# A change to a kernel

A Trainium2 kernel in raw Bass. Each change is traced through the code before it is run; then its result is given, and at the end why.

## The inputs

From the reference program:

~~~python
kernel_name = 'mk_cond_resid_d4_seqx_r8_0c6b38'
~~~

The reference program's inputs, by name, type and shape:

~~~text
x: float32 [32, 32, 256]
itok_B_0_7: int32 [32]
fside_8xS_0: float32 [8, 32]
itok_B_1_198: int32 [32]
itok_Bx257_0_4111: int32 [32, 257]
itok_B_37_3939: int32 [32]
itok_B_0_6: int32 [32]
L0_cond_weights: float32 [8, 32, 32]
L1_cond_weights: float32 [200, 32, 32]
L2_cond_Wq: float32 [256, 256]
L2_cond_Wk: float32 [128, 256]
L2_cond_Wv: float32 [128, 256]
L2_cond_Wo: float32 [256, 256]
L2_cond_q_norm_scale: float32 [32]
L2_cond_k_norm_scale: float32 [32]
L2_cond_k_blocks: float32 [4112, 4, 16, 32]
L2_cond_v_blocks: float32 [4112, 4, 16, 32]
L3_cond_W: float32 [256, 256]
L3_cond_A: float32 [8, 16, 256]
L3_cond_Bm: float32 [8, 256, 16]
L3_cond_scalings: float32 [8]
~~~

## The kernel

This version passes the check below. Parts that the changes do not touch are left out, as marked.

~~~python
import concourse.bass as bass
from concourse import mybir
from contextlib import ExitStack
import numpy as np
B, T, D = 32, 32, 256
TOK = B * T
NT = TOK // 128
BT = 128 // T
S0, S1 = 8, 200
H, G, HD = 8, 4, 32
BLK, WIN, NBLK = 16, 128, 257
NPOOL = 16 * NBLK
NSLOT = (WIN - 1 + T + BLK - 2) // BLK + 1
NKEY = NSLOT * BLK
HK = NKEY // 2
BR = 128 // NSLOT
RT = (B + BR - 1) // BR
RP = [min(BR, B - j * BR) * NSLOT for j in range(RT)]
NR = B * NSLOT
NA, RANK = 8, 16
SCALE = 256.0 ** -0.5
EPS = 1e-6
BIG = float(2.0 ** 100)
MAGIC = 1.5 * 2.0 ** 23
TWO_PI_HI = 6.28125
TWO_PI_LO = float(2 * np.pi - 6.28125)
PI_SAFE = 3.1415925
COLS_A = [("batch_in_tile", BT), ("channel", 1), ("read_batch", RT * B), ("slot", RT), ("read_row", RT),
          ("write_batch", B), ("half", 1), ("write_row", 1), ("offset", 8), ("code", 1), ("adapter", 1),
          ("index", 1), ("group_parity", 2), ("inv_freq", 16), ("half_sign", 32), ("subject", 2), ("same_channel", 32), ("other_parity", 2)]
COLS_B = [("ident", 128), ("iota", 128), ("later", 128), ("distance", NKEY), ("same_token", 128)]
def columns(table):
    at, out = 0, {}
    for name, n in table:
        out[name] = (at, at + n)
        at += n
    return out, at
AT_A, WA = columns(COLS_A)
AT_B, WB = columns(COLS_B)
def constants():
    p = np.arange(128)
    v = {}
    v["batch_in_tile"] = (p[:, None] // T == np.arange(BT)[None]).astype(np.float32)
# ... lines 44 to 59 left out
    v["half_sign"] = np.repeat(np.where(np.arange(32) < 16, 1.0, -1.0)[None], 128, 0)
    v["subject"] = p[:, None] // 32 + 4 * np.arange(2)[None]
    v["same_channel"] = (p[:, None] % 32) == np.arange(32)[None]
    v["other_parity"] = np.where((p // 64)[:, None] == np.arange(2)[None], 0.0, -100000.0)
    v["ident"] = p[:, None] == p[None]
    v["iota"] = np.repeat(p[None], 128, 0)
    v["later"] = (p[None] > p[:, None]) & (p[None] // 64 == p[:, None] // 64)
    c = np.arange(NKEY)
    v["distance"] = (c % NSLOT * BLK + c // NSLOT)[None] - (p % T)[:, None]
    v["same_token"] = (p[:, None] % T) == (p[None] % T)
    a = np.concatenate([v[n].astype(np.float32) for n, _ in COLS_A], 1)
    b = np.concatenate([v[n].astype(np.float32) for n, _ in COLS_B], 1)
    return np.ascontiguousarray(a), np.ascontiguousarray(b)
def build(nc, x, index_rows, fside, table, w0, w1, wqkvT_in, woT_in, norm_scales, kblocks, vblocks, w3T_in,
          aT_in, bT_in, scaling_rows, const_a, const_b, out):
    f32, bf16, i32 = mybir.dt.float32, mybir.dt.bfloat16, mybir.dt.int32
    ALU, ACT, AX = mybir.AluOpType, mybir.ActivationFunctionType, mybir.AxisListType
    x_rows = x.rearrange("(n b) t d -> (b t) n d", b=BT)
    out_rows = out.rearrange("(n b) t d -> (b t) n d", b=BT)
# ... lines 79 to 83 left out
    with ctx:
        def sb(name, shape, dt=f32):
            return ctx.enter_context(nc.sbuf_tensor(name, shape, dt))
        def sem(name):
            return ctx.enter_context(nc.semaphore(name))
        ca = sb("ca", [128, WA])
        cb = sb("cb", [128, WB])
        def A_(name):
            return ca[:, AT_A[name][0]:AT_A[name][1]]
        def B_(name):
            return cb[:, AT_B[name][0]:AT_B[name][1]]
        ident = B_("ident")
        spread = sb("spread", [128, BT, 128], bf16)
        vec_i = sb("vec_i", [128, 4, B], i32)
        vec = sb("vec", [128, 4, B])
        tokv = sb("tokv", [128, 4, NT])
        idx1f = sb("idx1f", [128, NT])
        idx1 = sb("idx1", [128, NT], i32)
        rkv = sb("rkv", [128, 4, RT])
        ridx = sb("ridx", [128, RT], i32)
        rblk_i = sb("rblk_i", [128, RT], i32)
        rblk = sb("rblk", [128, RT])
# ... lines 106 to 115 left out
        bias_all = sb("bias_all", [128, NT, BT])
        bias = sb("bias", [128, NT])
        tok = sb("tok", [128, 6, NT])
        pos = sb("pos", [128, 2 * NT])
        trig = sb("trig", [128, 2, 2 * NT, 16])
        nscale = sb("nscale", [128, 2, HD])
        nsign = sb("nsign", [128, 2, HD])
        rope_c = sb("rope_c", [128, 2 * NT, HD])
        rope_s = sb("rope_s", [128, 2 * NT, HD])
        dist = sb("dist", [128, 2, NKEY])
        maskb = sb("maskb", [128, NT, NKEY], bf16)
        fside_sb = sb("fside_sb", [S0, BT, HD])
        scal = sb("scal", [128, 1])
        amask = sb("amask", [128, B])
        w0_sb = sb("w0_sb", [128, 2, 32])
        subj = sb("subj", [128, 2, B])
        wg = sb("wg", [128, NT, 32])
        xs = sb("xs", [128, NT, D])
        kz = sb("kz", [128, RT, BLK * 128])
        early = kz[:, :, :].rearrange("p j n -> p (j n)")
        bd = early[:, 0:2048].rearrange("p (m n q) -> p m n q", m=2, n=NT)
        wqkvT = sb("wqkvT", [128, 2, 512])
        w3T = sb("w3T", [128, 2, D])
# ... lines 139 to 151 left out
        OH = sb("OH", [128, BLK, NR])
        KT = sb("KT", [128, B, NKEY])
        VT = sb("VT", [128, B, NKEY])
# ... lines 155 to 159 left out
        def squares(n, count):
            return (sq_a, sq_b)[n // (NT // 2)][:, n % (NT // 2):n % (NT // 2) + count, :]
# ... lines 162 to 164 left out
        ohb = OH[:, :, :].rearrange("p o r -> p (o r)").bitcast(bf16).rearrange("p (o r k) -> p o r k", o=BLK, k=2)
        rrow = vflat[:, 3456:3456 + NR]
        rtmp = eq[:, 0:RT * B].rearrange("p (j b) -> p j b", j=RT)
        pick4 = eq[:, 512:640].rearrange("p (v n b) -> p v n b", v=4, b=BT)
        pick0 = vflat[:, 3584:5632].rearrange("p (k n) -> p k n", k=2)
        turn = vflat[:, 3840:4352].rearrange("p (k n i) -> p k n i", k=2, n=2 * NT)
        red = vflat[:, 4352:4864].rearrange("p (k n i) -> p k n i", k=2, n=2 * NT)
        ang = vflat[:, 4864:5120].rearrange("p (n i) -> p n i", n=2 * NT)
        vz, kzc = kz, vraw
        NQB = 4
        QB = early[:, 0:NQB * 1024].rearrange("p (k b g q) -> p k b g q", k=NQB, b=BT, g=2)
        kflat = kraw[:, :, :].rearrange("p j n -> p (j n)")
        def carve(at, n):
            return kflat[:, at:at + n], at + n
        P_, at = carve(0, 3 * 2 * NKEY)
        P = P_.rearrange("p (k g c) -> p k g c", k=3, g=2)
        PT_, at = carve(at, 2 * 512)
        PT = PT_.rearrange("p (k n) -> p k n", k=2)
        V2_, at = carve(at, 4 * 256)
        V2 = V2_.rearrange("p (k n) -> p k n", k=4)
        QT_, at = carve(at, B * 2 * T)
        QT = QT_.rearrange("p (b q) -> p b q", b=B)
# ... lines 187 to 192 left out
        nmax = sb("nmax", [128, B, 2])
        rsum = sb("rsum", [128, B, 2])
        rinv = sb("rinv", [128, B, 2])
        bank = [ctx.enter_context(nc.psum_tensor(f"bank{i}", [128, 512], f32)) for i in range(8)]
# ... lines 197 to 218 left out
        v_mask = sem("v_mask")
        v_blk = sem("v_blk")
        v_oh = sem("v_oh")
        v_keep = sem("v_keep")
        v_x1 = sem("v_x1")
        v_x2 = sem("v_x2")
        v_zread = sem("v_zread")
        v_sums = sem("v_sums")
        v_mid = sem("v_mid")
        v_dist = sem("v_dist")
        v_rope = sem("v_rope")
        v_max = sem("v_max")
        v_v2 = sem("v_v2")
        v_norm = sem("v_norm")
        v_x3 = sem("v_x3")
        v_xam = sem("v_xam")
        v_fin = sem("v_fin")
        v_chain = sem("v_chain")
        g_ones = sem("g_ones")
        v_live = sem("v_live")
        a_oh = sem("a_oh")
        p_hit = sem("p_hit")
        s_wo = sem("s_wo")
        g_zk = sem("g_zk")
        g_zv = sem("g_zv")
        g_qb = sem("g_qb")
        a_ot = sem("a_ot")
        a_x3t = sem("a_x3t")
        a_same = sem("a_same")
        a_trig = sem("a_trig")
        a_wrow = sem("a_wrow")
        a_xt = sem("a_xt")
        a_sq = sem("a_sq")
        a_root = sem("a_root")
        a_z = sem("a_z")
        a_dist = sem("a_dist")
        a_qt = sem("a_qt")
        a_t1 = sem("a_t1")
        a_exp = sem("a_exp")
        a_pt = sem("a_pt")
        p_pick = sem("p_pick")
# ... lines 260 to 269 left out
        p_pt = sem("p_pt")
# ... lines 271 to 275 left out
        PICK_BANK = [0, 1]
        L0_BANK = [3, 4]
        L1_BANK = [5, 6]
        XT_BANK = [7, 2]
        Z_BANK = [4, 5, 6]
        QT_BANK = [0, 1]
        T1_BANK = [2, 3, 7, 4, 5, 6]
        S_BANK = [0, 1, 2]
        PT_BANK = [3, 4]
        V2_BANK, O_BANK, TAIL_BANK = 5, 6, 7
        NT1 = 2 * BLK
        HITS = {0: range(0, 4), 1: range(4, 8), 2: range(8, 12), 3: range(12, 16)}
        def t1_dst(k):
            return (VT if k < BLK else KT)[:, :, NSLOT * (k % BLK):NSLOT * (k % BLK) + NSLOT]
        def t1_src(k):
            return bank[T1_BANK[k % 6]][:, 0:NR].rearrange("p (b s) -> p b s", b=B)
        OH_DVE = 12
        def clear_args(dst, raw, j):
            r = RP[j]
            return (dst[0:r, j, :].rearrange("p (o g d) -> p g o d", g=G, o=BLK),
                    raw[0:r, j, :].rearrange("p (g o d) -> p g o d", g=G, o=BLK),
                    keep[0:r, j, :].unsqueeze(1).unsqueeze(3).broadcast_to([r, G, BLK, HD]))
        block = ctx.enter_context(nc.Block())
        @block.sync
        def _(sp):
            sp.dma_start(vec_i[:, :, :], index_rows.partition_broadcast(128)).then_inc(s_vec, 16)
            sp.dma_start(ca[:, :], const_a).then_inc(s_ca, 16)
            sp.dma_start(w0_sb[:, :, :], w0.rearrange("(k s) c d -> (s c) k d", k=2)).then_inc(s_w0, 16)
            sp.dma_start(fside_sb[:, :, :], fside.rearrange("s (a d) -> s a d", a=1).broadcast_to([S0, BT, HD]))\
                .then_inc(s_w0, 16)
            sp.dma_start(xs[:, 0:4, :], x_rows[:, 0:4, :]).then_inc(s_x[0], 16)
            sp.dma_start(xs[:, 4:8, :], x_rows[:, 4:8, :]).then_inc(s_x[1], 16)
            sp.dma_start(cb[:, :], const_b).then_inc(s_cb, 16)
            sp.dma_start(wqkvT[:, :, :], wqkvT_in).then_inc(s_wqkv, 16)
            sp.dma_start(nscale[:, :, :], norm_scales.partition_broadcast(128)).then_inc(s_small, 16)
            sp.dma_start(scal[:, :], scaling_rows).then_inc(s_small, 16)
            sp.dma_start(w3T[:, :, :], w3T_in).then_inc(s_w3, 16)
            sp.dma_start(abT[:, 0:256].rearrange("p (c n) -> p c n", c=2), aT_in).then_inc(s_w3, 16)
            sp.dma_start(abT[:, 256:512], bT_in).then_inc(s_w3, 16)
            sp.wait_ge(g_zk, RT)
            sp.dma_start(woT[:, :, :], woT_in).then_inc(s_wo, 16)
            for n in range(NT):
                sp.wait_ge(v_fin, n + 1)
                sp.dma_start(out_rows[:, n, :], xs[:, n, :]).then_inc(s_out, 16)
            sp.wait_ge(s_out, 16 * NT)
        @block.gpsimd
        def _(pool):
            pool.memset(eps[:, :], HD * EPS).then_inc(g_ones, 1)
            pool.memset(ones_b[:, :], 1.0).then_inc(g_ones, 1)
            def gather(dst, src, idx, done):
                pool.indirect_dma_start(out=dst, out_offset=None, in_=src,
                                        in_offset=bass.IndirectOffsetOnAxis(ap=idx, axis=0)).then_inc(done, 16)
            pool.wait_ge(v_idx1, 1)
            for n in range(NT):
                gather(wg[:, n, :], w1_rows, idx1[:, n:n + 1], s_g1)
            pool.wait_ge(v_idxt, 1)
            for j in range(RT):
                gather(rblk_i[0:RP[j], j:j + 1], table_rows, ridx[0:RP[j], j:j + 1], s_rt)
            for j in range(2):
                gather(wtab_i[:, j:j + 1], table_rows, widx[:, j:j + 1], s_wt)
            pool.wait_ge(s_rt, 16 * RT)
            for j in range(RT):
                gather(kraw[0:RP[j], j, :], k_rows, rblk_i[0:RP[j], j:j + 1], s_k)
            for j in range(RT):
                gather(vraw[0:RP[j], j, :], v_rows, rblk_i[0:RP[j], j:j + 1], s_v)
            pool.wait_ge(v_keep, 1)
            for raw, dst, landed, done in ((vraw, vz, s_v, g_zv), (kraw, kzc, s_k, g_zk)):
                pool.wait_ge(landed, 16 * RT)
                if dst is kzc:
                    pool.wait_ge(g_zv, RT)
                for j in range(RT):
                    pool.tensor_tensor(*clear_args(dst, raw, j), ALU.mult).then_inc(done, 1)
            pool.wait_ge(p_t1, BLK)
            pool.wait_ge(a_qt, NT)
            for n in range(NT):
                if n >= NQB:
                    pool.wait_ge(p_s, BT * (n - NQB + 1))
                for g in range(G):
                    src = QT[:, BT * n:BT * n + BT, :]
                    pool.tensor_tensor(QB[:, n % NQB, :, g // 2, 64 * (g % 2):64 * (g % 2) + 64], src,
                                       A_("batch_in_tile")[:, g:g + 1].unsqueeze(2).broadcast_to([128, BT, 2 * T]),
                                       ALU.mult).then_inc(g_qb, 1)
        @block.scalar
        def _(act):
            act.wait_ge(s_ca, 16)
            act.wait_ge(s_cb, 16)
            for b in range(BT):
                nc.scalar.activation(spread[:, b, :], B_("same_token"), ACT.Copy,
                                     scale=A_("batch_in_tile")[:, b:b + 1]).then_inc(a_same, 1)
            act.wait_ge(p_idx, 1)
            for h in range(2):
                nc.scalar.activation(wrow[:, 512 * h:512 * h + 512], bank[h][:, :], ACT.Copy).then_inc(a_wrow, 1)
            nc.scalar.activation(rrow, bank[3][:, 0:NR], ACT.Copy).then_inc(a_wrow, 1)
            for n in range(NT):
                act.wait_ge(p_xt, n + 1)
                nc.scalar.activation(xT[:, :, 128 * n:128 * n + 128],
                                     bank[XT_BANK[n % 2]][:, 0:256].rearrange("p (c t) -> p c t", c=2),
                                     ACT.Copy).then_inc(a_xt, 1)
                nc.scalar.activation(xTo[:, :, :, BT * n:BT * n + BT, :].rearrange("p c o b i -> p c o (b i)"),
                                     bank[XT_BANK[n % 2]][:, 256:512].rearrange("p (c o e) -> p c o e", c=2, o=BLK),
                                     ACT.Copy).then_inc(a_xt, 1)
            act.wait_ge(v_live, 1)
            for o in range(OH_DVE, BLK):
                nc.scalar.activation(OH[:, o, :], rrow, ACT.Square, bias=wlive16[:, o:o + 1], scale=-1.0)\
                    .then_inc(a_oh, 1)
            for o in range(OH_DVE, BLK):
                act.wait_ge(a_oh, o - OH_DVE + 1)
                nc.scalar.activation(OH[:, o, :], OH[:, o, :], ACT.Relu, bias=1.0, scale=-1.0).then_inc(a_oh, 1)
            act.wait_ge(v_angles, 1)
            nc.scalar.activation(trig[:, :, :, :], red[:, :, :, :], ACT.Sin).then_inc(a_trig, 1)
            def queries_out(n):
                act.wait_ge(p_qt, n + 1)
                src = bank[QT_BANK[n % 2]][:, 0:256].rearrange("p (h b t) -> p b h t", h=2, b=BT)
                dst = QT[:, BT * n:BT * n + BT, :].rearrange("p b (h t) -> p b h t", h=2)
                nc.scalar.activation(dst, src, ACT.Copy).then_inc(a_qt, 1)
            def root(m):
                act.wait_ge(v_sums, m + 1)
                nc.scalar.activation(ss[:, 1, 2 * m:2 * m + 2, :], ss[:, 0, 2 * m:2 * m + 2, :], ACT.Sqrt,
                                     bias=eps[:, 0:1]).then_inc(a_root, 1)
            act.wait_ge(g_ones, 2)
            for n in range(NT):
                if n >= 4 and n % 2 == 0:
                    root(n // 2 - 2)
                act.wait_ge(p_z, n + 1)
                z = bank[Z_BANK[n % 3]]
                nc.scalar.activation(squares(n, 1), z[:, 0:384].unsqueeze(1), ACT.Square).then_inc(a_sq, 1)
                nc.scalar.activation(qr[:, n, :], z[:, 0:256], ACT.Copy).then_inc(a_z, 1)
                nc.scalar.activation(new[:, n, :, :], z[:, 256:512].rearrange("p (k q) -> p k q", k=2), ACT.Copy)\
                    .then_inc(a_z, 1)
            root(NT // 2 - 2)
            for k in range(NT1):
                if k == 3:
                    root(NT // 2 - 1)
                if k == BLK:
                    act.wait_ge(g_zk, RT)
                    act.wait_ge(v_sums, NT // 2)
                if k >= BLK and k % 2 == 0:
                    queries_out((k - BLK) // 2)
                act.wait_ge(p_t1, k + 1)
                nc.scalar.activation(t1_dst(k), t1_src(k), ACT.Copy).then_inc(a_t1, 1)
                if k >= BLK and k % 2 == 0:
                    n = (k - BLK) // 2
                    act.wait_ge(v_mid, 1)
                    if n >= 2:
                        act.wait_ge(v_dist, n - 1)
                    nc.scalar.activation(dist[:, n % 2, :], B_("distance"), ACT.Square, bias=tok[:, 5, n:n + 1])\
                        .then_inc(a_dist, 1)
            def pt_out(b):
                act.wait_ge(p_pt, b + 1)
                if b >= 2:
                    act.wait_ge(p_o, b - 1)
                nc.scalar.activation(PT[0:HK, b % 2, :], bank[PT_BANK[b % 2]][0:HK, :], ACT.Copy).then_inc(a_pt, 1)
            def heads_out(n):
                act.wait_ge(p_o, BT * n + BT)
                if n >= 1:
                    act.wait_ge(p_y, n)
                nc.scalar.activation(oT[:, :, :].rearrange("p h (b t) -> p b h t", b=BT),
                                     bank[O_BANK][:, 0:256].rearrange("p (b h t) -> p b h t", b=BT, h=2),
                                     ACT.Copy).then_inc(a_ot, 1)
            def x3_out(n):
                act.wait_ge(p_x3t, n + 1)
                nc.scalar.activation(x3T[:, :, :], bank[TAIL_BANK][:, 0:256].rearrange("p (c t) -> p c t", c=2),
                                     ACT.Copy).then_inc(a_x3t, 1)
            for i in range(B + 6):
                if i < B:
                    act.wait_ge(v_max, i + 1)
                    if i >= 3:
                        act.wait_ge(p_pt, i - 2)
                    for g in range(2):
                        nc.scalar.activation(P[:, i % 3, g, :], bank[S_BANK[i % 3]][:, NKEY * g:NKEY * g + NKEY],
                                             ACT.Exp, bias=nmax[:, i, g:g + 1], scale=SCALE,
                                             accum_out=rsum[:, i, g:g + 1]).then_inc(a_exp, 1)
                if 2 <= i < B + 2:
                    pt_out(i - 2)
                if i >= 6 and (i - 6) % BT == 0:
                    heads_out((i - 6) // BT)
                if i >= 8 and (i - 8) % BT == 0:
                    x3_out((i - 8) // BT)
        @block.vector
        def _(dve):
            V = nc.vector
            chain = [0]
            def link(ins):
                chain[0] += 1
                ins.then_inc(v_chain, 1)
                dve.wait_ge(v_chain, chain[0])
            def blocks_of(dst, src):
                link(V.tensor_scalar(dst, src, (1.0 - BLK) / 2, 1.0 / BLK, ALU.add, ALU.mult))
                link(V.tensor_scalar(dst, dst, MAGIC, None, ALU.add))
                link(V.tensor_scalar(dst, dst, MAGIC, None, ALU.subtract))
# ... lines 466 to 469 left out
                                 A_("batch_in_tile").unsqueeze(1).unsqueeze(1).broadcast_to([128, 4, NT, BT]),
# ... lines 471 to 477 left out
            for h in range(2):
                b = slice(B // 2 * h, B // 2 * h + B // 2)
                V.tensor_tensor(pick0[:, :, 512 * h:512 * h + 512].rearrange("p k (b c) -> p k b c", c=32),
                                subj[:, :, b].unsqueeze(3).broadcast_to([128, 2, B // 2, 32]),
                                A_("same_channel").unsqueeze(1).unsqueeze(1).broadcast_to([128, 2, B // 2, 32]),
                                ALU.mult).then_inc(v_pick0, 1)
            V.tensor_scalar(hot[:, :], vec[0:S0, 0, :], A_("index")[0:S0, :], None, ALU.is_equal).then_inc(v_hot, 1)
            link(V.tensor_tensor(rtmp[:, :, :], A_("read_batch").rearrange("p (j b) -> p j b", j=RT),
                                 vec[:, 2, :].unsqueeze(1).broadcast_to([128, RT, B]), ALU.mult))
# ... lines 487 to 499 left out
            def block_diagonal(m, h, src):
                n = slice(4 * h, 4 * h + 4)
                V.tensor_tensor(bd[:, m, n, :].rearrange("p n (b d) -> p n b d", b=BT),
                                src.unsqueeze(2).broadcast_to([128, 4, BT, 32]),
                                A_("batch_in_tile").unsqueeze(1).unsqueeze(3).broadcast_to([128, 4, BT, 32]),
                                ALU.mult).then_inc(v_bd, 1)
            def picked_weights(h):
                dve.wait_ge(p_pick, h + 1)
                block_diagonal(0, h, bank[PICK_BANK[h]][:, 0:128].rearrange("p (n d) -> p n d", n=4))
# ... lines 509 to 516 left out
                                 A_("batch_in_tile").unsqueeze(1).broadcast_to([128, NT, BT]), ALU.mult))
# ... lines 518 to 523 left out
            def add_mix0(g):
                dve.wait_ge(p_l0, g + 1)
                for n in (2 * g, 2 * g + 1):
                    V.scalar_tensor_tensor(xs[:, n, :], bank[L0_BANK[g % 2]][:, 256 * (n % 2):256 * (n % 2) + 256],
                                           bias[:, n:n + 1], xs[:, n, :], ALU.add, ALU.add).then_inc(v_x1, 1)
            def add_mix1(g):
                dve.wait_ge(p_l1, g + 1)
                V.tensor_tensor(xs[:, 2 * g:2 * g + 2, :],
                                bank[L1_BANK[g % 2]][:, :].rearrange("p (n d) -> p n d", n=2),
                                xs[:, 2 * g:2 * g + 2, :], ALU.add).then_inc(v_x2, 1)
# ... lines 534 to 540 left out
            for n in range(NT // 2):
                V.tensor_scalar(perm[:, n, :], B_("iota"), tok[:, 2, n:n + 1], None, ALU.is_equal).then_inc(v_perm, 1)
            add_mix0(3)
            dve.wait_ge(s_wt, 32)
# ... lines 545 to 551 left out
            for n in range(NT // 2, NT):
                V.tensor_scalar(perm[:, n, :], B_("iota"), tok[:, 2, n:n + 1], None, ALU.is_equal).then_inc(v_perm, 1)
            add_mix1(1)
            dve.wait_ge(a_wrow, 3)
# ... lines 556 to 562 left out
            V.tensor_tensor(wlive16[:, :].rearrange("p (j k) -> p j k", k=2),
                            wlive[:, :].unsqueeze(2).broadcast_to([128, 8, 2]),
                            A_("other_parity").unsqueeze(1).broadcast_to([128, 8, 2]), ALU.add).then_inc(v_live, 1)
            dve.wait_ge(v_live, 1)
            for o in range(OH_DVE):
# ... lines 568 to 582 left out
            link(V.scalar_tensor_tensor(red[:, :, :, :], turn[:, :, :, :], -TWO_PI_LO, red[:, :, :, :],
                                        ALU.mult, ALU.add))
            link(V.tensor_scalar(red[:, 1, :, :], red[:, 1, :, :], float(np.pi / 2), None, ALU.add))
            V.tensor_scalar(red[:, :, :, :], red[:, :, :, :], PI_SAFE, -PI_SAFE, ALU.min, ALU.max)\
                .then_inc(v_angles, 1)
            dve.wait_ge(p_hit, BLK * RT)
            V.tensor_scalar(keep[0:RP[0], 0:2, :], bank[0][0:RP[0], 0:2 * BLK].rearrange("p (j o) -> p j o", j=2),
                            -1.0, 1.0, ALU.mult, ALU.add)
            V.tensor_scalar(keep[0:RP[2], 2, :], bank[0][0:RP[2], 2 * BLK:3 * BLK], -1.0, 1.0, ALU.mult, ALU.add)\
                .then_inc(v_keep, 1)
            dve.wait_ge(v_keep, 1)
            dve.wait_ge(s_small, 32)
            dve.wait_ge(a_trig, 1)
            link(V.tensor_scalar(nscale[:, :, :], nscale[:, :, :], 1.0, float(HD) ** 0.5, ALU.add, ALU.mult))
            link(V.tensor_tensor(nsign[:, :, :], nscale[:, :, :],
                                 A_("half_sign").unsqueeze(1).broadcast_to([128, 2, HD]), ALU.mult))
            for k in range(2):
                t = slice(NT * k, NT * k + NT)
                for f, (dst, sc) in enumerate(((rope_s, nsign), (rope_c, nscale))):
                    last = V.tensor_tensor(
                        dst[:, t, :].rearrange("p n (h i) -> p n h i", h=2),
                        trig[:, f, t, :].unsqueeze(2).broadcast_to([128, NT, 2, 16]),
                        sc[:, k, :].rearrange("p (h i) -> p h i", h=2).unsqueeze(1).broadcast_to([128, NT, 2, 16]),
                        ALU.mult)
            link(last)
            def sum_squares(m):
                dve.wait_ge(a_sq, 2 * m + 2)
                V.tensor_reduce(ss[:, 0, 2 * m:2 * m + 2, :], squares(2 * m, 2).rearrange("p n (h d) -> p n h d", h=12),
                                AX.X, ALU.add).then_inc(v_sums, 1)
            sum_squares(0)
            for m in range(NT // 2):
# ... lines 614 to 633 left out
                for n in (2 * m, 2 * m + 1):
                    rotated = V.tensor_tensor(qr[:, n, :].rearrange("p (h g d) -> p g h d", h=2, g=G),
                                              ra[:, n % 2, 0:H, :].rearrange("p (g h) d -> p g h d", h=2),
                                              ss[:, 2, n, 0:H].rearrange("p (g h) -> p g h", h=2).unsqueeze(3)
                                              .broadcast_to([128, G, 2, HD]), ALU.mult)
                rotated.then_inc(v_rope, 1)
                V.tensor_tensor(new[:, t, 0, :].rearrange("p n (h d) -> p n h d", h=G), ra[:, :, H:12, :],
                                ss[:, 2, t, H:12].unsqueeze(3).broadcast_to([128, 2, G, HD]), ALU.mult)\
                    .then_inc(v_rope, 1)
            link(V.tensor_scalar(tok[:, 1, :], tokv[:, 2, :], float(1 - WIN), 0.0, ALU.add, ALU.max))
            blocks_of(tok[:, 3, :], tok[:, 1, :])
            link(V.scalar_tensor_tensor(tok[:, 4, :], tok[:, 3, :], float(BLK), tokv[:, 2, :], ALU.mult, ALU.subtract))
            V.tensor_scalar(tok[:, 5, :], tok[:, 4, :], WIN / 2 - 0.5, None, ALU.add).then_inc(v_mid, 1)
            for n in range(NT):
                dve.wait_ge(a_dist, n + 1)
                V.tensor_scalar(maskb[:, n, :], dist[:, n % 2, :], (WIN / 2) ** 2, -BIG, ALU.is_gt, ALU.mult)\
                    .then_inc(v_dist, 1)
            V.tensor_scalar(amask[:, :], vec[:, 3, :], A_("adapter"), scal[:, 0:1], ALU.is_equal, ALU.mult)\
                .then_inc(v_mask, 1)
            tail = bank[TAIL_BANK]
            def normalise(b):
                dve.wait_ge(a_exp, 2 * (b + 1))
                link(V.reciprocal(rinv[:, b, :], rsum[:, b, :]))
                for g in range(2):
                    V.tensor_scalar(P[:, b % 3, g, :], P[:, b % 3, g, :], rinv[:, b, g:g + 1], None, ALU.mult)\
                        .then_inc(v_norm, 1)
            def add_attention(n):
                dve.wait_ge(p_y, n + 1)
                V.tensor_tensor(xs[:, n, :], tail[:, 0:256], xs[:, n, :], ALU.add).then_inc(v_x3, 1)
            def pick_adapter(n):
                dve.wait_ge(p_xa, n + 1)
                V.tensor_tensor(xam[:, :].rearrange("p (b t) -> p b t", b=BT),
                                tail[:, 256:384].rearrange("p (b t) -> p b t", b=BT),
                                amask[:, BT * n:BT * n + BT].unsqueeze(2).broadcast_to([128, BT, T]),
                                ALU.mult).then_inc(v_xam, 1)
            def add_last(n):
                dve.wait_ge(p_h, n + 1)
                V.tensor_tensor(xs[:, n, :], tail[:, 0:256], xs[:, n, :], ALU.add).then_inc(v_fin, 1)
            for i in range(B + 7):
                if i < B:
                    dve.wait_ge(p_s, i + 1)
                    link(V.tensor_reduce(nmax[:, i, :], bank[S_BANK[i % 3]][:, 0:2 * NKEY]
                                         .rearrange("p (g c) -> p g c", g=2), AX.X, ALU.max))
                    V.tensor_scalar(nmax[:, i, :], nmax[:, i, :], -SCALE, None, ALU.mult).then_inc(v_max, 1)
                if 1 <= i < B + 1:
                    normalise(i - 1)
                if i < B and i % 2 == 0:
                    dve.wait_ge(p_v2, i // 2 + 1)
                    if i >= 4:
                        dve.wait_ge(p_o, i - 2)
                    V.tensor_copy(V2[0:HK, i % 4:i % 4 + 2, :],
                                  bank[V2_BANK][0:HK, :].rearrange("p (b n) -> p b n", b=2)).then_inc(v_v2, 1)
                n, r = (i - 7) // BT, (i - 7) % BT
# ... lines 687 to 694 left out
        def _(pe):
            M = nc.tensor.matmul
            X = nc.tensor.transpose
            def half(w, c, h):
                return w[:, h, 128 * c:128 * c + 128]
            pe.wait_ge(s_w0, 32)
            for h in range(2):
                pe.wait_ge(v_pick0, h + 1)
                for n in range(4):
                    for k in range(2):
                        last = M(bank[PICK_BANK[h]][:, 32 * n:32 * n + 32],
                                 pick0[:, k, 512 * h + 128 * n:512 * h + 128 * n + 128], w0_sb[:, k, :],
                                 start=(k == 0), stop=(k == 1))
                last.then_inc(p_pick, 1)
            pe.wait_ge(v_hot, 1)
            M(bank[2][:, 0:B], fside_sb[:, :, :].rearrange("s a d -> s (a d)"), hot[:, :], start=True, stop=True)\
                .then_inc(p_bias, 1)
            def spread_block_numbers():
                pe.wait_ge(s_cb, 16)
                pe.wait_ge(v_blk, 2)
                for j in range(8):
                    X(bank[j // 4][:, 128 * (j % 4):128 * (j % 4) + 128], wblk[:, j:j + 1].broadcast_to([128, 128]), ident)
                for j in range(RT):
                    last = X(bank[3][:, BR * NSLOT * j:BR * NSLOT * j + RP[j]],
                             rblk[0:RP[j], j:j + 1].broadcast_to([RP[j], 128]), ident[0:RP[j], 0:RP[j]])
                last.then_inc(p_idx, 1)
            for m, (banks, done, added) in enumerate(((L0_BANK, p_l0, v_x1), (L1_BANK, p_l1, v_x2))):
                for g in range(4):
# ... lines 723 to 733 left out
                    for n in (2 * g, 2 * g + 1):
                        last = M(bank[banks[g % 2]][:, 256 * (n % 2):256 * (n % 2) + 256], bd[:, m, n, :],
                                 xs[:, n, :], start=True, stop=True)
                    last.then_inc(done, 1)
            pe.wait_ge(v_perm, NT)
            for n in range(NT):
# ... lines 740 to 746 left out
                for c in range(2):
                    last = M(bank[XT_BANK[n % 2]][:, 256 + 128 * c:384 + 128 * c], half(xs, c, n),
                             perm[:, n, :], start=True, stop=True, is_transpose=True)
                last.then_inc(p_xt, 1)
            def queries(n):
                pe.wait_ge(v_rope, 2 * (n // 2) + 1)
                if n >= 2:
                    pe.wait_ge(a_qt, n - 1)
                for h in range(2):
                    last = X(bank[QT_BANK[n % 2]][:, 128 * h:128 * h + 128],
                             qr[:, n, 128 * h:128 * h + 128], ident)
                last.then_inc(p_qt, 1)
            pe.wait_ge(s_wqkv, 16)
            pe.wait_ge(a_xt, 2 * NT)
            for n in range(NT):
                if n in HITS:
                    pe.wait_ge(g_ones, 2)
                    for o in HITS[n]:
# ... lines 765 to 768 left out
                        for j in range(RT):
                            M(bank[0][0:RP[j], BLK * j + o:BLK * j + o + 1],
                              ohb[:, o, BR * NSLOT * j:BR * NSLOT * j + RP[j], 1], ones_b[:, :],
                              start=True, stop=True).then_inc(p_hit, 1)
                if n >= 3:
                    pe.wait_ge(a_z, 2 * (n - 2))
# ... lines 775 to 777 left out
                for c in range(2):
                    last = M(z[:, 256:512], xTo[:, c, 2 * n:2 * n + 2, :, :].rearrange("p o b i -> p (o b i)"),
                             wqkvT[:, c, 256:512], start=(c == 0), stop=(c == 1))
                last.then_inc(p_z, 1)
            for k in range(NT1):
                kind, o = k // BLK, k % BLK
# ... lines 784 to 796 left out
                for j in range(RT):
                    M(z[:, BR * NSLOT * j:BR * NSLOT * j + RP[j]],
                      clean[0:RP[j], j, 128 * o:128 * o + 128], ident[0:RP[j], 0:RP[j]],
                      start=(j == 0), stop=False, is_transpose=True, skip_group_check=True)
                M(z[:, 0:NR], new[:, o // 2, 1 - kind, :], OH[:, o, :], start=False, stop=True,
                  skip_group_check=True).then_inc(p_t1, 1)
            tail = bank[TAIL_BANK]
            def scores(b):
                if b >= 3:
                    pe.wait_ge(a_exp, 2 * (b - 2))
                n = b // BT
                if b % BT == 0:
                    pe.wait_ge(g_qb, G * (n + 1))
                z = bank[S_BANK[b % 3]][:, 0:2 * NKEY].rearrange("p (g c) -> p g c", g=2)
                M(z, spread[:, b % BT, :], maskb[:, n, :].unsqueeze(1).broadcast_to([128, 2, NKEY]),
                  start=True, stop=False)
                for g in range(2):
                    last = M(z[:, g, :], QB[:, n % NQB, b % BT, g, :], KT[:, b, :], start=False, stop=(g == 1))
                last.then_inc(p_s, 1)
            def values(b):
                if b >= 2:
                    pe.wait_ge(v_v2, b // 2)
                for q in range(4):
                    last = X(bank[V2_BANK][0:HK, 128 * q:128 * q + 128],
                             VT[:, b + q // 2, HK * (q % 2):HK * (q % 2) + HK], ident)
                last.then_inc(p_v2, 1)
            def turn_probs(b):
                pe.wait_ge(v_norm, 2 * (b + 1))
                if b >= 2:
                    pe.wait_ge(a_pt, b - 1)
                for g in range(2):
                    for c in range(2):
                        q = 2 * g + c
                        last = X(bank[PT_BANK[b % 2]][0:HK, 128 * q:128 * q + 128],
                                 P[:, b % 3, g, HK * c:HK * c + HK], ident)
                last.then_inc(p_pt, 1)
            def weigh(b):
                pe.wait_ge(a_pt, b + 1)
# ... lines 835 to 837 left out
                for c in range(2):
                    for g in range(G):
                        last = M(bank[O_BANK][32 * g:32 * g + 32, 64 * (b % BT):64 * (b % BT) + 64],
# ... lines 841 to 843 left out
                                 start=(c == 0), stop=(c == 1))
                last.then_inc(p_o, 1)
            def project(n):
                pe.wait_ge(a_ot, n + 1)
                if n >= 1:
                    pe.wait_ge(v_fin, n)
                for h in range(2):
                    last = M(tail[:, 0:256], oT[:, h, :], woT[:, h, :], start=(h == 0), stop=(h == 1))
                last.then_inc(p_y, 1)
            def turn_x3(n):
                pe.wait_ge(v_x3, n + 1)
                for c in range(2):
                    last = X(tail[:, 128 * c:128 * c + 128], half(xs, c, n), ident)
                last.then_inc(p_x3t, 1)
            def adapter_in(n):
                pe.wait_ge(a_x3t, n + 1)
                for c in range(2):
                    last = M(tail[:, 256:384], abT[:, 128 * c:128 * c + 128], x3T[:, c, :],
                             start=(c == 0), stop=(c == 1))
                last.then_inc(p_xa, 1)
            def adapter_out(n):
                pe.wait_ge(v_xam, n + 1)
                for c in range(2):
                    M(tail[:, 0:256], x3T[:, c, :], w3T[:, c, :], start=(c == 0), stop=False)
                M(tail[:, 0:256], xam[:, :], abT[:, 256:512], start=False, stop=True).then_inc(p_h, 1)
            pe.wait_ge(v_mask, 1)
            pe.wait_ge(a_same, BT)
            pe.wait_ge(a_t1, NT1)
            pe.wait_ge(a_qt, NT)
            pe.wait_ge(s_w3, 48)
            pe.wait_ge(s_wo, 16)
            for i in range(B + 7):
                n, r = (i - 7) // BT, (i - 7) % BT
                if i < B:
                    scores(i)
                    if i % 2 == 0:
# ... lines 880 to 892 left out
def kernel(**inputs):
# ... lines 894 to 899 left out
    def give(name, a):
        a = _np.ascontiguousarray(a)
        name = "in_" + name
        arrays[name] = a
        args.append(nc.dram_tensor(name, a.shape, _mybir.dt.from_np(a.dtype), kind="ExternalInput").ap())
    def rows(w):
        return w.T.reshape(2, 128, w.shape[0]).transpose(1, 0, 2)
# ... lines 907 to 924 left out
    args.append(nc.dram_tensor("out_0_dram", (B, T, D), _mybir.dt.float32, kind="ExternalOutput").ap())
# ... lines 926 to 929 left out
~~~

## The check

Each version is built for the chip and then run in the instruction-level simulator with its race detector on. The run must end, and the outputs must be finite and agree with the reference within bounds. A version can fail by a data race, a semaphore race, a deadlock, NaN or inf, wrong values, a read of memory that it has not written, or a refusal by the build. The simulator fills memory that was never written with NaN and refuses most reads of bytes that still belong to an earlier tile.

## Change 1, to the kernel above

~~~diff
--- before.py
+++ after.py
@@ -28,7 +28,7 @@
 COLS_A = [("batch_in_tile", BT), ("channel", 1), ("read_batch", RT * B), ("slot", RT), ("read_row", RT),
           ("write_batch", B), ("half", 1), ("write_row", 1), ("offset", 8), ("code", 1), ("adapter", 1),
           ("index", 1), ("group_parity", 2), ("inv_freq", 16), ("half_sign", 32), ("subject", 2), ("same_channel", 32), ("other_parity", 2)]
-COLS_B = [("ident", 128), ("iota", 128), ("later", 128), ("distance", NKEY), ("same_token", 128)]
+COLS_B = [("ident", 128), ("iota", 128), ("later", 128), ("distance", NKEY)]
 def columns(table):
     at, out = 0, {}
     for name, n in table:
@@ -66,7 +66,6 @@
     v["later"] = (p[None] > p[:, None]) & (p[None] // 64 == p[:, None] // 64)
     c = np.arange(NKEY)
     v["distance"] = (c % NSLOT * BLK + c // NSLOT)[None] - (p % T)[:, None]
-    v["same_token"] = (p[:, None] % T) == (p[None] % T)
     a = np.concatenate([v[n].astype(np.float32) for n, _ in COLS_A], 1)
     b = np.concatenate([v[n].astype(np.float32) for n, _ in COLS_B], 1)
     return np.ascontiguousarray(a), np.ascontiguousarray(b)
@@ -93,7 +92,6 @@
         def B_(name):
             return cb[:, AT_B[name][0]:AT_B[name][1]]
         ident = B_("ident")
-        spread = sb("spread", [128, BT, 128], bf16)
         vec_i = sb("vec_i", [128, 4, B], i32)
         vec = sb("vec", [128, 4, B])
         tokv = sb("tokv", [128, 4, NT])
@@ -123,7 +121,7 @@
         rope_c = sb("rope_c", [128, 2 * NT, HD])
         rope_s = sb("rope_s", [128, 2 * NT, HD])
         dist = sb("dist", [128, 2, NKEY])
-        maskb = sb("maskb", [128, NT, NKEY], bf16)
+        mid = sb("mid", [128, 4, B])
         fside_sb = sb("fside_sb", [S0, BT, HD])
         scal = sb("scal", [128, 1])
         amask = sb("amask", [128, B])
@@ -171,8 +169,9 @@
         red = vflat[:, 4352:4864].rearrange("p (k n i) -> p k n i", k=2, n=2 * NT)
         ang = vflat[:, 4864:5120].rearrange("p (n i) -> p n i", n=2 * NT)
         vz, kzc = kz, vraw
-        NQB = 4
+        NQB = 3
         QB = early[:, 0:NQB * 1024].rearrange("p (k b g q) -> p k b g q", k=NQB, b=BT, g=2)
+        masks = early[:, NQB * 1024:NQB * 1024 + B * NKEY // 2].bitcast(bf16).rearrange("p (b c) -> p b c", b=B)
         kflat = kraw[:, :, :].rearrange("p j n -> p (j n)")
         def carve(at, n):
             return kflat[:, at:at + n], at + n
@@ -225,7 +224,7 @@
         v_zread = sem("v_zread")
         v_sums = sem("v_sums")
         v_mid = sem("v_mid")
-        v_dist = sem("v_dist")
+        g_mask = sem("g_mask")
         v_rope = sem("v_rope")
         v_max = sem("v_max")
         v_v2 = sem("v_v2")
@@ -244,7 +243,6 @@
         g_qb = sem("g_qb")
         a_ot = sem("a_ot")
         a_x3t = sem("a_x3t")
-        a_same = sem("a_same")
         a_trig = sem("a_trig")
         a_wrow = sem("a_wrow")
         a_xt = sem("a_xt")
@@ -346,8 +344,14 @@
                 for j in range(RT):
                     pool.tensor_tensor(*clear_args(dst, raw, j), ALU.mult).then_inc(done, 1)
             pool.wait_ge(p_t1, BLK)
-            pool.wait_ge(a_qt, NT)
+            def mask(b):
+                pool.wait_ge(a_dist, b + 1)
+                pool.tensor_scalar(masks[:, b, :], dist[:, b % 2, :], (WIN / 2) ** 2, BIG, ALU.is_gt, ALU.mult)\
+                    .then_inc(g_mask, 1)
+            for b in range(BT):
+                mask(b)
             for n in range(NT):
+                pool.wait_ge(a_qt, n + 1)
                 if n >= NQB:
                     pool.wait_ge(p_s, BT * (n - NQB + 1))
                 for g in range(G):
@@ -355,13 +359,13 @@
                     pool.tensor_tensor(QB[:, n % NQB, :, g // 2, 64 * (g % 2):64 * (g % 2) + 64], src,
                                        A_("batch_in_tile")[:, g:g + 1].unsqueeze(2).broadcast_to([128, BT, 2 * T]),
                                        ALU.mult).then_inc(g_qb, 1)
+                if n < NT - 1:
+                    for b in range(BT * (n + 1), BT * (n + 2)):
+                        mask(b)
         @block.scalar
         def _(act):
             act.wait_ge(s_ca, 16)
             act.wait_ge(s_cb, 16)
-            for b in range(BT):
-                nc.scalar.activation(spread[:, b, :], B_("same_token"), ACT.Copy,
-                                     scale=A_("batch_in_tile")[:, b:b + 1]).then_inc(a_same, 1)
             act.wait_ge(p_idx, 1)
             for h in range(2):
                 nc.scalar.activation(wrow[:, 512 * h:512 * h + 512], bank[h][:, :], ACT.Copy).then_inc(a_wrow, 1)
@@ -403,6 +407,12 @@
                 nc.scalar.activation(new[:, n, :, :], z[:, 256:512].rearrange("p (k q) -> p k q", k=2), ACT.Copy)\
                     .then_inc(a_z, 1)
             root(NT // 2 - 2)
+            def distances(b):
+                act.wait_ge(v_mid, 1)
+                if b >= 2:
+                    act.wait_ge(g_mask, b - 1)
+                nc.scalar.activation(dist[:, b % 2, :], B_("distance"), ACT.Square, bias=mid[:, 3, b:b + 1])\
+                    .then_inc(a_dist, 1)
             for k in range(NT1):
                 if k == 3:
                     root(NT // 2 - 1)
@@ -414,12 +424,7 @@
                 act.wait_ge(p_t1, k + 1)
                 nc.scalar.activation(t1_dst(k), t1_src(k), ACT.Copy).then_inc(a_t1, 1)
                 if k >= BLK and k % 2 == 0:
-                    n = (k - BLK) // 2
-                    act.wait_ge(v_mid, 1)
-                    if n >= 2:
-                        act.wait_ge(v_dist, n - 1)
-                    nc.scalar.activation(dist[:, n % 2, :], B_("distance"), ACT.Square, bias=tok[:, 5, n:n + 1])\
-                        .then_inc(a_dist, 1)
+                    distances((k - BLK) // 2)
             def pt_out(b):
                 act.wait_ge(p_pt, b + 1)
                 if b >= 2:
@@ -438,13 +443,13 @@
                                      ACT.Copy).then_inc(a_x3t, 1)
             for i in range(B + 6):
                 if i < B:
-                    act.wait_ge(v_max, i + 1)
-                    if i >= 3:
-                        act.wait_ge(p_pt, i - 2)
+                    act.wait_ge(v_max, 2 * i + 2)
                     for g in range(2):
-                        nc.scalar.activation(P[:, i % 3, g, :], bank[S_BANK[i % 3]][:, NKEY * g:NKEY * g + NKEY],
-                                             ACT.Exp, bias=nmax[:, i, g:g + 1], scale=SCALE,
+                        nc.scalar.activation(P[:, i % 3, g, :], P[:, i % 3, g, :],
+                                             ACT.Exp, bias=nmax[:, i, g:g + 1], scale=-1.0,
                                              accum_out=rsum[:, i, g:g + 1]).then_inc(a_exp, 1)
+                if NT <= i + NT < B:
+                    distances(i + NT)
                 if 2 <= i < B + 2:
                     pt_out(i - 2)
                 if i >= 6 and (i - 6) % BT == 0:
@@ -593,7 +598,10 @@
             dve.wait_ge(v_keep, 1)
             dve.wait_ge(s_small, 32)
             dve.wait_ge(a_trig, 1)
-            link(V.tensor_scalar(nscale[:, :, :], nscale[:, :, :], 1.0, float(HD) ** 0.5, ALU.add, ALU.mult))
+            for k, factor in enumerate((-SCALE, 1.0)):
+                scaled = V.tensor_scalar(nscale[:, k, :], nscale[:, k, :], 1.0, factor * float(HD) ** 0.5,
+                                         ALU.add, ALU.mult)
+            link(scaled)
             link(V.tensor_tensor(nsign[:, :, :], nscale[:, :, :],
                                  A_("half_sign").unsqueeze(1).broadcast_to([128, 2, HD]), ALU.mult))
             for k in range(2):
@@ -640,14 +648,10 @@
                 V.tensor_tensor(new[:, t, 0, :].rearrange("p n (h d) -> p n h d", h=G), ra[:, :, H:12, :],
                                 ss[:, 2, t, H:12].unsqueeze(3).broadcast_to([128, 2, G, HD]), ALU.mult)\
                     .then_inc(v_rope, 1)
-            link(V.tensor_scalar(tok[:, 1, :], tokv[:, 2, :], float(1 - WIN), 0.0, ALU.add, ALU.max))
-            blocks_of(tok[:, 3, :], tok[:, 1, :])
-            link(V.scalar_tensor_tensor(tok[:, 4, :], tok[:, 3, :], float(BLK), tokv[:, 2, :], ALU.mult, ALU.subtract))
-            V.tensor_scalar(tok[:, 5, :], tok[:, 4, :], WIN / 2 - 0.5, None, ALU.add).then_inc(v_mid, 1)
-            for n in range(NT):
-                dve.wait_ge(a_dist, n + 1)
-                V.tensor_scalar(maskb[:, n, :], dist[:, n % 2, :], (WIN / 2) ** 2, -BIG, ALU.is_gt, ALU.mult)\
-                    .then_inc(v_dist, 1)
+            link(V.tensor_scalar(mid[:, 0, :], vec[:, 2, :], float(1 - WIN), 0.0, ALU.add, ALU.max))
+            blocks_of(mid[:, 1, :], mid[:, 0, :])
+            link(V.scalar_tensor_tensor(mid[:, 2, :], mid[:, 1, :], float(BLK), vec[:, 2, :], ALU.mult, ALU.subtract))
+            V.tensor_scalar(mid[:, 3, :], mid[:, 2, :], WIN / 2 - 0.5, None, ALU.add).then_inc(v_mid, 1)
             V.tensor_scalar(amask[:, :], vec[:, 3, :], A_("adapter"), scal[:, 0:1], ALU.is_equal, ALU.mult)\
                 .then_inc(v_mask, 1)
             tail = bank[TAIL_BANK]
@@ -672,9 +676,13 @@
             for i in range(B + 7):
                 if i < B:
                     dve.wait_ge(p_s, i + 1)
-                    link(V.tensor_reduce(nmax[:, i, :], bank[S_BANK[i % 3]][:, 0:2 * NKEY]
-                                         .rearrange("p (g c) -> p g c", g=2), AX.X, ALU.max))
-                    V.tensor_scalar(nmax[:, i, :], nmax[:, i, :], -SCALE, None, ALU.mult).then_inc(v_max, 1)
+                    dve.wait_ge(g_mask, i + 1)
+                    if i >= 3:
+                        dve.wait_ge(p_pt, i - 2)
+                    for g in range(2):
+                        V.tensor_tensor_reduce(P[:, i % 3, g, :], bank[S_BANK[i % 3]][:, NKEY * g:NKEY * g + NKEY],
+                                               masks[:, i, :], 1.0, BIG, ALU.add, ALU.min,
+                                               nmax[:, i, g:g + 1]).then_inc(v_max, 1)
                 if 1 <= i < B + 1:
                     normalise(i - 1)
                 if i < B and i % 2 == 0:
@@ -803,15 +811,13 @@
             tail = bank[TAIL_BANK]
             def scores(b):
                 if b >= 3:
-                    pe.wait_ge(a_exp, 2 * (b - 2))
+                    pe.wait_ge(v_max, 2 * (b - 2))
                 n = b // BT
                 if b % BT == 0:
                     pe.wait_ge(g_qb, G * (n + 1))
                 z = bank[S_BANK[b % 3]][:, 0:2 * NKEY].rearrange("p (g c) -> p g c", g=2)
-                M(z, spread[:, b % BT, :], maskb[:, n, :].unsqueeze(1).broadcast_to([128, 2, NKEY]),
-                  start=True, stop=False)
                 for g in range(2):
-                    last = M(z[:, g, :], QB[:, n % NQB, b % BT, g, :], KT[:, b, :], start=False, stop=(g == 1))
+                    last = M(z[:, g, :], QB[:, n % NQB, b % BT, g, :], KT[:, b, :], start=True, stop=True)
                 last.then_inc(p_s, 1)
             def values(b):
                 if b >= 2:
@@ -867,7 +873,6 @@
                     M(tail[:, 0:256], x3T[:, c, :], w3T[:, c, :], start=(c == 0), stop=False)
                 M(tail[:, 0:256], xam[:, :], abT[:, 256:512], start=False, stop=True).then_inc(p_h, 1)
             pe.wait_ge(v_mask, 1)
-            pe.wait_ge(a_same, BT)
             pe.wait_ge(a_t1, NT1)
             pe.wait_ge(a_qt, NT)
             pe.wait_ge(s_w3, 48)
~~~

### Trace

1. The diff in order.
 - `COLS_B`, `constants`: drop "same_token"; `cb` narrows.
 - SBUF: `spread` and `maskb` go; `mid` [128,4,32] is added.
 - `NQB` 4 to 3; `masks` is a bf16 view of `early` after `QB`.
 - Semaphores: `g_mask` replaces `v_dist`; `a_same` goes.
 - Pool: `mask(b)` for 32 batches interleaved with the QB writes; `a_qt` is awaited per tile.
 - ACT: spread copies go; `distances(b)` runs for 32 batches; Exp works in place on `P` with scale -1.
 - DVE: query norm scale times -SCALE; `mid` computed from `vec`; mask loop gone; `tensor_tensor_reduce` from the S bank into `P` and `nmax`.
 - PE: mask matmul gone, each group start and stop; `scores` waits on `v_max`.

2. Shapes. NSLOT = 173//16+1 = 11, NKEY = 176, RT = 3, NT = 8, BT = 4. `early` has 3*2048 = 6144 floats. QB takes 0..3072. `masks` takes 32*176/2 = 2816 floats, ending at 5888. The bitcast gives 5632 = 32*176 elements. It fits. SBUF falls: 1024+2816+512 bytes leave, 512 arrive. `WB` and the `cb` slice offsets follow from `COLS_B`; `kernel` is partly left out.

3. Does a mask write hit live bytes of `kz`? Before this, `kz` holds the cleared values that PE transposes for k < 16. Pool waits `p_t1 >= BLK`, so the 16 value groups are complete. `bd` was read long before. The first mask also needs `a_dist` 1, which follows `v_mid`, after the whole rope loop. Other names carved from `early` do not appear in the printed lines; some allocations are left out.

4. Does dropping the full `a_qt` wait expose QB? QB n reads `QT[4n..4n+3]`, written by `queries_out(n)`, and Pool waits `a_qt >= n+1`. The K phase of T1 reads `kzc = vraw`, not `kz`. Ordered.

5. QB reuse with three slots. n = 3 waits `p_s >= 4`, so scores 0..3 have read slot 0; n = 7 waits `p_s >= 20`, covering slot 1 used by n = 4 (batches 16..19). Exact.

6. `dist` double buffer. `distances(2)` waits `g_mask >= 1`, so mask 0 is done reading slot 0; `distances(31)` waits 30, so mask 29 is done. Mask b waits `a_dist >= b+1`. Each semaphore has a single incrementing engine.

7. Can ACT and Pool lock up? `distances(0..7)` run at k = 16..30; `distances(7)` waits `g_mask` 6, needing mask 5, behind QB 0, needing `a_qt` 1, issued at k = 16. `distances(8..31)` run at i = 0..23. At i = 10, `distances(18)` waits `g_mask` 17, so mask 16, behind QB 3, which needs `p_s` 4: already met. At i = 23, mask 29 sits behind QB 6, needing `p_s` 16. scores(8) needs QB 2, hence mask 11, hence `distances(11)` at i = 3. scores(28) needs mask 31, from i = 23. No cycle.

8. Does the DVE wait on `p_pt >= i-2` close a cycle? It needs `turn_probs(i-3)`, which needs `v_norm` 2(i-2), from `normalise(i-3)` in DVE trip i-2. It also needs `a_pt` i-4, from ACT `pt_out(i-5)` in trip i-3. PE's scores(i) needs `v_max` 2(i-2), from DVE trip i-3; values(i) needs the V2 copy of trip i-2. Every edge points backwards. PE's loop placement is partly left out; ACT already waited for the same count before exp(i), ahead of its own heads and x3 work.

9. `P` hazards. DVE writes slot i%3 after PE's reading of i-3. Exp waits `v_max >= 2i+2`, so both groups are written; normalise(b) waits `a_exp` 2(b+1). At first use the bytes belong to `kraw`: Pool's reads end before `g_zk`, ACT waits it at k = 16, PE waits `a_t1` 32, and DVE waits `p_s`. Closed by that chain.

10. S banks. scores(3) waits `v_max` 2, both reads of bank 0 by trip 0; scores(31) waits 58, trip 28. ACT no longer reads these banks, so losing `a_exp` there is harmless. Does start on group 1 spoil group 0? The Trainium skill's PSUM page says first_mm clears bits and not data, and group 0 is already a complete product, so its data stays.

11. Operands. The reduce has one PSUM input (`bank`) and one SBUF input (`masks`, bf16), with SBUF outputs; one PSUM tensor input is allowed. Pool's `tensor_scalar` reads and writes SBUF only. 2^100 is exact in bf16. The argument order 1.0, BIG, add, min fits scale, initial value, two operators; a builder refusal has no printed basis.

12. Values. Query norm gains -1/16, a power of two, so the bank holds -SCALE*s. `P = z + {0,BIG}`; the minimum is -max(SCALE*s). Exp(-P + min) gives exp(SCALE*s - max), at most 1; masked entries underflow to 0. No inf forms. Row k = 0 of `nscale` feeds slots 0..7 of the rope tables; its use for queries is in left-out lines, though scaling keys there would break against cached keys.

13. Is the mask row right? Score partition is 64*(g%2)+32*h+t, so p%32 = t, matching `(p % T)` in "distance". `mid[:,3,b]` applies the old formula to `vec[:,2,b]`, broadcast on all partitions by the index DMA. `blocks_of` links its steps; the other `mid` steps before the last are linked, and `v_mid`, on the last, gates ACT.

14. The first of two `nscale` writes has no link of its own. The second, on the same DVE queue, is linked, and the skill's TensorE page calls that queue strict FIFO; the wait on the later one stands before `nsign`. The rope tables use the same last-one link with `link(last)`. Closes on FIFO order.

15. Removed waits: `a_same` guarded only `spread`; DVE's `a_dist` waits guarded only `maskb`. `v_mask` still follows `amask`. `B_("distance")` is read by ACT after `s_cb`.

16. Weighing: no fault stands. The riskiest new access is the mask write into `kz` bytes 12288 to 23552 per partition, closed by `pool.wait_ge(p_t1, BLK)`; the next is the DVE write of `P`, closed by `dve.wait_ge(p_pt, i - 2)`. The remaining doubt lies in aliases and PE loop lines left out. The forecast is a pass.

Verdict before the run: it passes the check (chance of passing: 86 in 100).

### Result

The version passed the check.

## Why change 1 passed

A near version deadlocked:

~~~text
DeadlockException: Deadlock detected!
simulate(): machine quiescent with 13 timeline(s) still parked — deadlock:
  Core 0: ACT waits for PL, PL waits for ACT.
  Core 0: ACT is stuck at I-405 (Activation, kernel.py:414): g_mask (Sem132) is 0 and must be >= 1. PL I-161 (TensorScalarPtr, kernel.py:350) would add 1, but comes 1 instruction after I-160, where PL is stuck; 31 more instructions would add to it.
  Core 0: PL is stuck at I-160 (EventSemaphore, just before kernel.py:350): a_qt (Sem158) is 3 and must be >= 8. ACT I-409 (Activation, kernel.py:394) would add 1, but comes 2 instructions after I-405, where ACT is stuck; 4 more instructions would add to it.
[cut]
~~~

From that version to this one:

~~~diff
--- before.py
+++ after.py
@@ -345,5 +345,4 @@
                     pool.tensor_tensor(*clear_args(dst, raw, j), ALU.mult).then_inc(done, 1)
             pool.wait_ge(p_t1, BLK)
-            pool.wait_ge(a_qt, NT)
             def mask(b):
                 pool.wait_ge(a_dist, b + 1)
@@ -353,4 +352,5 @@
                 mask(b)
             for n in range(NT):
+                pool.wait_ge(a_qt, n + 1)
                 if n >= NQB:
                     pool.wait_ge(p_s, BT * (n - NQB + 1))
~~~

The pass could most easily have been lost in the cycle between ACT and Pool. ACT's T1 loop alternates `queries_out(n)`, which feeds `a_qt`, with `distances(n)`, which from b = 2 waits `g_mask >= b - 1`. Pool is the only source of `g_mask`.

In this version Pool passes `pool.wait_ge(p_t1, BLK)` and runs masks 0 to 3 with no wait on `a_qt`. It then takes `pool.wait_ge(a_qt, n + 1)` once per tile. The tightest need inside the T1 loop is `distances(7)`, which wants `g_mask` 6, so mask 5. That mask stands behind QB 0, which needs only `a_qt` 1, given at k = 16.

The near version had `pool.wait_ge(a_qt, NT)` before the first mask. Its message shows Pool at I-160 with `a_qt` 3 of 8, and ACT at I-405 with `g_mask` 0 of 1. These fit `queries_out(0)` to `queries_out(2)` done and `distances(2)` at k = 20 waiting for mask 0. The fourth `a_qt` increment, I-409, lies behind I-405.

The deciding rule comes from the code and the message: an engine stopped at a wait cannot issue the later instruction that its partner needs. In the kernel before the change the full wait was harmless, because `dist` was drained by DVE through `v_dist`, not by Pool.

The trace in hindsight. The forecast was right. Step 7 decided it: it follows `distances(7)` to mask 5, QB 0 and `a_qt` 1, and then the later trips i = 10 and i = 23, whose counts recompute correctly. Step 4 closed the data side of the split wait with `a_qt >= n+1`.



Steps 2, 3, 8 and 12 rested partly on left-out lines: `kernel`, other aliases, PE's loop placement and the use of `nscale` row 0 for queries. Step 11 took the argument order of `tensor_tensor_reduce` from its fit. The pass settles these for the build, the simulator and the check. It does not settle chip behaviour, which is not run.

To carry over. When work that frees a double buffer moves to another engine, check each bulk wait on that engine against what the producer must still issue: here, a wait for all eight `a_qt` ahead of the first mask blocks ACT after three.
